# A change to a kernel

A Trainium2 kernel in raw Bass. Each change is traced through the code before it is run; then its result is given, and at the end why.

## The inputs

From the reference program:

~~~python
kernel_name = 'mk_gnn_preln_d2_gnn_r64_66c376'
~~~

The reference program's inputs, by name, type and shape:

~~~text
x: float32 [100000, 48]
src: int32 [25000]
dst: int32 [25000]
edge_attr_32: float32 [25000, 32]
edge_weight: float32 [25000]
L0_gnn_w: float32 [48, 48]
L0_gnn_b: float32 [48]
L1_gnn_W1: float32 [128, 128]
L1_gnn_b1: float32 [128]
L1_gnn_W2: float32 [128, 48]
L1_gnn_b2: float32 [48]
~~~

## The kernel

This version passes the check below.

~~~python
import concourse.bass as bass
from concourse import mybir
from contextlib import ExitStack
N, D, E = 100000, 48, 25000
DE, HID = 32, 128
P = 128
GT = 4
GE = GT * P
NG = -(-E // GE)
SLOTS = 4
AHEAD1, AHEAD2 = 36, 36
ROWS = -(-N // P)
NPAD = ROWS * P
SPARE = GE
TABLE = NPAD + SPARE
CHUNK = 23
NC = ROWS // CHUNK
BESIDE1, BESIDE2 = 2, 3
EPS = 1e-5
def gnn_kernel(nc, x, ids, dst_rows, ew, ea, w, b, w1, b1, w2, b2, out):
    f32, i32 = mybir.dt.float32, mybir.dt.int32
    ALU, ACT, AX = mybir.AluOpType, mybir.ActivationFunctionType, mybir.AxisListType
    assert ROWS % CHUNK == 0 and NC <= AHEAD1 < NG - 2 and NC <= AHEAD2 < NG - 2 and AHEAD1 % SLOTS == AHEAD2 % SLOTS == 0
    table = nc.dram_tensor("table", (TABLE, 2 * D), f32, kind="Internal").ap()
    table_parts = table.rearrange("n (k d) -> (n k) d", k=2)
    x_v = x.rearrange("(p r) d -> p (r d)", p=P)
    table_v = table[0:NPAD, :].rearrange("(p r) d -> p (r d)", p=P)
    table_spare = table[NPAD:TABLE, :].rearrange("(p r) d -> p (r d)", p=P)
    out_v = out[0:NPAD, :].rearrange("(p r) d -> p (r d)", p=P)
    out_spare = out[NPAD:TABLE, :].rearrange("(p r) d -> p (r d)", p=P)
    with ExitStack() as ctx:
        def sb(name, shape, dt=f32):
            return ctx.enter_context(nc.sbuf_tensor(name, shape, dt))
        def sem(name):
            return ctx.enter_context(nc.semaphore(name))
        def slot_sems(name):
            return [sem(f"{name}{s}") for s in range(SLOTS)]
        ident = sb("ident", [P, P])
        earlier = sb("earlier", [P, GE])
        spare_i = sb("spare_i", [P, GT], i32)
        spare = sb("spare", [P, GT])
        w_sb = sb("w_sb", [D + 1, D + 1])
        w1_sb = sb("w1_sb", [P, HID])
        w2_sb = sb("w2_sb", [HID, D])
        b1_sb = sb("b1_sb", [1, HID])
        ones = sb("ones", [1, P])
        b_sb = sb("b_sb", [P, D])
        b2_sb = sb("b2_sb", [P, D])
        eps = sb("eps", [P, 1])
        sum_row_all = sb("sum_row_all", [P, NG * GT], i32)
        row_all = sb("row_all", [P, NG * GT], i32)
        tot_all = sb("tot_all", [P, NG * GT * D])
        count_all = sb("count_all", [P, NG * GT])
        idx = sb("idx", [P, SLOTS, 2 * GT], i32)
        weight = sb("weight", [P, SLOTS, GT])
        dst_row = sb("dst_row", [P, SLOTS, GE], i32)
        dst_col = sb("dst_col", [P, SLOTS, GT])
        raw1 = sb("raw1", [P, SLOTS, GT, D])
        raw2 = sb("raw2", [P, SLOTS, GT, 2, 2 * D])
        x1 = sb("x1", [P, SLOTS, 2 * GT, D])
        cat = sb("cat", [P, SLOTS, GT, 2 * D + DE])
        same = sb("same", [P, 2, GT, GE])
        wh = sb("wh", [P, SLOTS, GT, D + 1])
        xc = sb("xc", [P, SLOTS, 2 * GT, D])
        sq = sb("sq", [P, SLOTS, 2 * GT, D])
        var = sb("var", [P, SLOTS, 2 * GT])
        std = sb("std", [P, SLOTS, 2 * GT])
        sumT = sb("sumT", [P, 2, GE])
        row = sb("row", [P, SLOTS * max(BESIDE1, BESIDE2), GT], i32)
        tot = sb("tot", [P, SLOTS * max(BESIDE1, BESIDE2), GT * D])
        scratch = sb("scratch", [P, GT, GE], mybir.dt.bfloat16)
        n_before = sb("n_before", [P, GT])
        offset = sb("offset", [P, GT])
        lead = sb("lead", [P, GT])
        row_f = sb("row_f", [P, GT])
        total = sb("total", [P, 2 * GT])
        rstd = sb("rstd", [P, 2 * GT])
        scale = sb("scale", [P, GT])
        bias2 = sb("bias2", [P, SLOTS, GT, D])
        catT = sb("catT", [P, GE])
        hid = sb("hid", [P, GT, HID])
        node_rows = sb("node_rows", [P, SLOTS, CHUNK, 2, D])
        x_rows = sb("x_rows", [P, SLOTS, CHUNK, D])
        zero = sb("zero", [P, SPARE // P * 2 * D])
        def bank(name):
            return ctx.enter_context(nc.psum_tensor(name, [P, GE], f32))
        ps_sum = [bank(f"ps_sum{s}") for s in range(2)]
        ps_out = [bank(f"ps_out{s}") for s in range(2)]
        ps_catT = bank("ps_catT")
        ps_hid = bank("ps_hid")
        masks, masks_ready, spare_ready = sem("masks"), sem("masks_ready"), sem("spare_ready")
        consts_loaded, w_loaded, bias_loaded = sem("consts_loaded"), sem("w_loaded"), sem("bias_loaded")
        consts_set, bias_filled = sem("consts_set"), sem("bias_filled")
        zero_ready, spare_stored = sem("zero_ready"), sem("spare_stored")
        vector_step = sem("vector_step")
        pool_turns = sem("pool_turns")
        class Layer:
            def __init__(self, n):
                self.loaded = slot_sems(f"loaded{n}_")
                self.gathered = slot_sems(f"gathered{n}_")
                self.added = sem(f"added{n}")
                self.centred = sem(f"centred{n}")
                self.squared = sem(f"squared{n}")
                self.var_ready = sem(f"var_ready{n}")
                self.std_ready = sem(f"std_ready{n}")
                self.row_ready = sem(f"row_ready{n}")
                self.h_ready = sem(f"h_ready{n}")
                self.summed = sem(f"summed{n}")
                self.sumT_ready = sem(f"sumT_ready{n}")
                self.product = sem(f"product{n}")
                self.tot_ready = sem(f"tot_ready{n}")
                self.staged = sem(f"staged{n}")
        one, two = Layer(1), Layer(2)
        transposed, catT_ready = sem("transposed"), sem("catT_ready")
        hidden, hid_ready = sem("hidden"), sem("hid_ready")
        x_loaded, table_stored = slot_sems("x_loaded"), slot_sems("table_stored")
        x_placed = sem("x_placed")
        rows_loaded, out_stored = slot_sems("rows_loaded"), slot_sems("out_stored")
        out_ready = sem("out_ready")
        def wait(eng, s, value):
            if not isinstance(value, int) or value > 0:
                eng.wait_ge(s, value)
        def steps(eng, start, end, body, turn=SLOTS):
            first = min(end, (start // turn + 1) * turn)
            turns = max(0, end - first) // turn
            for k in range(start, first):
                body(k, k % turn, k // turn)
            if turns:
                with eng.Fori(first // turn, first // turn + turns) as i:
                    for s in range(turn):
                        body(i * turn + s, s, i)
            for k in range(first + turns * turn, end):
                body(k, k % turn, k // turn)
        def phases(eng, body, *flags, cut=0):
            cuts = sorted({0, cut, NG, *(c for f in flags for c in f)})
            for a, z in zip(cuts, cuts[1:]):
                on = [f[0] <= a < f[1] for f in flags]
                steps(eng, a, z, lambda k, s, n: body(k, s, n, *on))
        def full_end(beside):
            return NG if beside < 4 else NG - 2
        def added_beside(ahead, beside):
            return beside * (full_end(beside) - ahead)
        def begun(g, back=1):
            return not isinstance(g, int) or g >= back
        block = ctx.enter_context(nc.Block())
        @block.sync
        def _(sp):
            sp.dma_start(b_sb[:, :], b.partition_broadcast(P)).then_inc(bias_loaded, 16)
            def load_x(c, s, n):
                wait(sp, x_placed, c - SLOTS + 1)
                sp.dma_start(x_rows[:, s, :, :].rearrange("p r d -> p (r d)"), x_v[:, bass.ts(c, CHUNK * D)])\
                    .then_inc(x_loaded[s], 16)
            def load1(g, s, n):
                wait(sp, one.h_ready, g - SLOTS + 1)
                sp.dma_start(idx[:, s, :], ids[:, bass.ts(g, 2 * GT)]).then_inc(one.loaded[s], 16)
                sp.dma_start(dst_row[:, s, :], dst_rows[bass.ts(g, GE)].partition_broadcast(P)).then_inc(one.loaded[s], 16)
                sp.dma_start(weight[:, s, :], ew[:, bass.ts(g, GT)]).then_inc(one.loaded[s], 16)
            def load_both(g, s, n, with_x=True):
                load1(g, s, n)
                if with_x:
                    load_x(g, s, n)
            for g in range(SLOTS):
                load_both(g, g, 0)
            sp.dma_start(b2_sb[:, :], b2.partition_broadcast(P)).then_inc(consts_loaded, 16)
            sp.dma_start(w1_sb[:, :], w1).then_inc(consts_loaded, 16)
            sp.dma_start(w2_sb[:, :], w2).then_inc(consts_loaded, 16)
            sp.dma_start(b1_sb[:, :], b1.rearrange("(a n) -> a n", a=1)).then_inc(consts_loaded, 16)
            sp.wait_ge(masks_ready, 1)
            sp.dma_start(w_sb[0:D, 0:D], w).then_inc(w_loaded, 16)
            steps(sp, SLOTS, NC, load_both)
            steps(sp, NC, NG, lambda g, s, n: load_both(g, s, n, False))
            def load2(g, s, n):
                wait(sp, two.h_ready, g - SLOTS + 1)
                wait(sp, transposed, g - SLOTS + 1)
                sp.dma_start(idx[:, s, :], ids[:, bass.ts(g, 2 * GT)]).then_inc(two.loaded[s], 16)
                sp.dma_start(dst_row[:, s, :], dst_rows[bass.ts(g, GE)].partition_broadcast(P)).then_inc(two.loaded[s], 16)
                sp.dma_start(cat[:, s, :, 2 * D:], ea[:, bass.ts(g, GT), :]).then_inc(two.loaded[s], 16)
            def load_rows(c, s, n):
                wait(sp, out_ready, c - SLOTS + 1)
                sp.dma_start(node_rows[:, s, :, :, :].rearrange("p r k d -> p (r k d)"),
                             table_v[:, bass.ts(c, CHUNK * 2 * D)]).then_inc(rows_loaded[s], 16)
            def load2_rows(g, s, n, with_rows):
                load2(g, s, n)
                if with_rows:
                    load_rows(g, s, n)
            sp.wait_ge(one.added, 16 * GT * NG)
            phases(sp, load2_rows, (0, NC))
            sp.wait_ge(two.added, 16 * GT * NG)
            for s in range(SLOTS):
                sp.wait_ge(out_stored[s], 16 * len(range(s, NC, SLOTS)))
            sp.wait_ge(spare_stored, 32)
        @block.gpsimd
        def _(pool):
            nc.gpsimd.memset(ident[:, :], 0.0).then_inc(masks, 1)
            nc.gpsimd.memset(earlier[:, :], 1.0).then_inc(masks, 1)
            pool.wait_ge(masks, 2)
            nc.gpsimd.affine_select(out=ident[:, :], in_=ident[:, :], compare_op=ALU.not_equal, fill=1.0,
                                    base=0, pattern=[[-1, P]], channel_multiplier=1).then_inc(masks, 1)
            nc.gpsimd.affine_select(out=earlier[:, :], in_=earlier[:, :], compare_op=ALU.is_gt, fill=0.0,
                                    base=GE - P, pattern=[[-1, GE]], channel_multiplier=1).then_inc(masks, 1)
            pool.wait_ge(masks, 4)
            nc.gpsimd.tensor_copy(w_sb[:, :], ident[0:D + 1, 0:D + 1]).then_inc(masks_ready, 1)
            nc.gpsimd.iota(spare_i[:, :], pattern=[[P, GT]], base=NPAD, channel_multiplier=1).then_inc(spare_ready, 1)
            def gather(source, to, s, column, done):
                pool.indirect_dma_start(to, None, source, bass.IndirectOffsetOnAxis(ap=idx[:, s, column:column + 1], axis=0),
                                        bounds_check=NPAD - 1, oob_is_err=False).then_inc(done, 16)
            def gather1(g, s, n, tiles):
                pool.wait_ge(one.loaded[s], 48 * (n + 1))
                pool.sem_inc(pool_turns, 1)
                for t in tiles:
                    gather(x, raw1[:, s, t, :], s, t, one.gathered[s])
            def gather2(g, s, n, tiles):
                pool.wait_ge(two.loaded[s], 48 * (n + 1))
                pool.sem_inc(pool_turns, 1)
                for t in tiles:
                    gather(table, raw2[:, s, t, 0, :], s, GT + t, two.gathered[s])
                    gather(table, raw2[:, s, t, 1, :], s, t, two.gathered[s])
            def add(to, layer, g, o):
                pool.wait_ge(layer.staged, g + 1)
                wait(pool, layer.added, g * (16 * GT))
                pool.sem_inc(pool_turns, 1)
                for t in range(GT):
                    pool.indirect_dma_start(to, bass.IndirectOffsetOnAxis(ap=row[:, o, t:t + 1], axis=0),
                                            tot[:, o, t * D:(t + 1) * D], None, compute_op=ALU.add).then_inc(layer.added, 16)
            def run_layer(to, layer, gather_group, ahead, beside, start_ready):
                steps(pool, 0, ahead, lambda g, s, n: gather_group(g, s, n, range(GT)))
                start_ready()
                def gather_and_add(k, s, n):
                    for q in range(beside):
                        gather_group(k, s, n, range(q * GT // beside, (q + 1) * GT // beside))
                        add(to, layer, k * beside + (q - beside * ahead), beside * s + q)
                steps(pool, ahead, full_end(beside), gather_and_add)
                g = added_beside(ahead, beside)
                for k in range(full_end(beside), NG):
                    gather_group(k, k % SLOTS, k // SLOTS, range(GT))
                    add(to, layer, g, g % (SLOTS * beside))
                    g += 1
                steps(pool, g, NG, lambda g, o, n: add(to, layer, g, o), turn=SLOTS * beside)
            def table_ready():
                for s in range(SLOTS):
                    pool.wait_ge(table_stored[s], 16 * len(range(s, NC, SLOTS)))
                pool.wait_ge(spare_stored, 32)
            def out_started():
                for s in range(SLOTS):
                    pool.wait_ge(out_stored[s], 16 * len(range(s, NC, SLOTS)))
            run_layer(table_parts, one, gather1, AHEAD1, BESIDE1, table_ready)
            pool.wait_ge(one.added, 16 * GT * NG)
            run_layer(out, two, gather2, AHEAD2, BESIDE2, out_started)
        @block.vector
        def _(dve):
            nc.vector.memset(ones[:, :], 1.0).then_inc(consts_set, 1)
            nc.vector.memset(eps[:, :], EPS).then_inc(consts_set, 1)
            nc.vector.memset(wh[:, :, :, D:D + 1], 1.0).then_inc(consts_set, 1)
            nc.vector.memset(zero[:, :], 0.0).then_inc(zero_ready, 1)
            dve.wait_ge(bias_loaded, 16)
            for s in range(SLOTS):
                nc.vector.tensor_copy(node_rows[:, s, :, 1, :], b_sb[:, :].unsqueeze(1).broadcast_to([P, CHUNK, D]))\
                    .then_inc(bias_filled, 1)
            dve.wait_ge(spare_ready, 1)
            nc.vector.tensor_copy(spare[:, :], spare_i[:, :]).then_inc(consts_set, 1)
            dve.wait_ge(consts_set, 4)
            dve.wait_ge(masks, 4)
            def over_features(a):
                return a.unsqueeze(2).broadcast_to([P, a.shape[1], D])
            def chain(base):
                count = [0]
                def link(instruction):
                    instruction.then_inc(vector_step, 1)
                    count[0] += 1
                    dve.wait_ge(vector_step, base + count[0])
                return link, count
            def compare(s):
                for t in range(GT):
                    last = nc.vector.tensor_scalar(same[:, s % 2, t, :], dst_row[:, s, :], dst_col[:, s, t:t + 1], None, ALU.is_equal)
                return last
            def centre(layer, s, rows, link):
                count = rows.shape[1]
                link(nc.vector.tensor_reduce(total[:, 0:count], rows, AX.X, ALU.add))
                nc.vector.scalar_tensor_tensor(out=xc[:, s, 0:count, :], in0=over_features(total[:, 0:count]), scalar=-1.0 / D,
                                               in1=rows, op0=ALU.mult, op1=ALU.add).then_inc(layer.centred, 1)
            LINKS1 = 8
            def group1(g, s, n):
                link, links = chain(g * LINKS1)
                dve.wait_ge(one.loaded[s], 48 * (n + 1))
                link(nc.vector.tensor_copy(dst_col[:, s, :], idx[:, s, GT:2 * GT]))
                dve.wait_ge(one.gathered[s], 16 * GT * (n + 1))
                centre(one, s, raw1[:, s, :, :], link)
                wait(dve, one.summed, g - 1)
                compare(s)
                for t in range(GT):
                    last = nc.vector.scalar_tensor_tensor(
                        out=scratch[:, t, 0:(t + 1) * P], in0=dst_row[:, s, 0:(t + 1) * P], scalar=dst_col[:, s, t:t + 1],
                        in1=earlier[:, GE - (t + 1) * P:GE], op0=ALU.is_equal, op1=ALU.mult, accum_out=n_before[:, t:t + 1])
                dve.wait_ge(one.squared, g + 1)
                nc.vector.tensor_reduce(var[:, s, 0:GT], sq[:, s, 0:GT, :], AX.X, ALU.add).then_inc(one.var_ready, 1)
                link(last)
                link(nc.vector.tensor_tensor(offset[:, :], dst_col[:, s, :], spare[:, :], ALU.subtract))
                link(nc.vector.scalar_tensor_tensor(out=lead[:, :], in0=n_before[:, :], scalar=0.0, in1=offset[:, :],
                                                    op0=ALU.is_equal, op1=ALU.mult))
                link(nc.vector.tensor_tensor(row_f[:, :], lead[:, :], spare[:, :], ALU.add))
                nc.vector.tensor_copy(row_all[:, bass.ts(g, GT)], row_f[:, :])
                nc.vector.tensor_scalar(sum_row_all[:, bass.ts(g, GT)], row_f[:, :], 2.0, 1.0, ALU.mult, ALU.add)\
                    .then_inc(one.row_ready, 1)
                dve.wait_ge(one.std_ready, g + 1)
                link(nc.vector.reciprocal(rstd[:, 0:GT], std[:, s, 0:GT]))
                link(nc.vector.tensor_tensor(scale[:, :], rstd[:, 0:GT], weight[:, s, :], ALU.mult))
                nc.vector.scalar_tensor_tensor(out=wh[:, s, :, 0:D], in0=xc[:, s, 0:GT, :], scalar=0.0,
                                               in1=over_features(scale[:, :]), op0=ALU.max, op1=ALU.mult).then_inc(one.h_ready, 1)
                assert links[0] == LINKS1, links
            steps(dve, 0, NG, group1)
            dve.wait_ge(consts_loaded, 64)
            def total2(g, s, link):
                link(nc.vector.tensor_tensor(bias2[:, s, :, :], b2_sb[:, :].unsqueeze(1).broadcast_to([P, GT, D]),
                                             over_features(count_all[:, bass.ts(g, GT)]), ALU.mult))
                dve.wait_ge(two.product, g + 1)
                nc.vector.tensor_tensor(tot_all[:, bass.ts(g, GT * D)], ps_out[s % 2][:, 0:GT * D],
                                        bias2[:, s, :, :].rearrange("p t d -> p (t d)"), ALU.add).then_inc(two.tot_ready, 1)
            LINKS2 = 5
            def group2(g, s, n):
                link, links = chain(g * LINKS2 + NG * LINKS1)
                dve.wait_ge(two.loaded[s], 48 * (n + 1))
                link(nc.vector.tensor_copy(dst_col[:, s, :], idx[:, s, GT:2 * GT]))
                dve.wait_ge(two.gathered[s], 32 * GT * (n + 1))
                parts = raw2[:, s, :, :, :].rearrange("p t k d -> p (t k) d")
                link(nc.vector.scalar_tensor_tensor(out=x1[:, s, :, :], in0=parts[:, :, D:2 * D], scalar=0.0,
                                                    in1=parts[:, :, 0:D], op0=ALU.max, op1=ALU.add))
                centre(two, s, x1[:, s, :, :], link)
                wait(dve, two.summed, g - 1)
                compare(s)
                dve.wait_ge(two.squared, g + 1)
                nc.vector.tensor_reduce(var[:, s, :], sq[:, s, :, :], AX.X, ALU.add).then_inc(two.var_ready, 1)
                if begun(g, 2):
                    total2(g - 2, (s - 2) % SLOTS, link)
                else:
                    link(nc.vector.memset(scratch[:, 0, 0:1], 0.0))
                dve.wait_ge(two.std_ready, g + 1)
                link(nc.vector.reciprocal(rstd[:, :], std[:, s, :]))
                for k in range(2):
                    scales = rstd[:, :].rearrange("p (t k) -> p k t", k=2)[:, k, :]
                    last = nc.vector.scalar_tensor_tensor(
                        out=cat[:, s, :, k * D:(k + 1) * D], in0=xc[:, s, :, :].rearrange("p (t k) d -> p k t d", k=2)[:, k, :, :],
                        scalar=0.0, in1=over_features(scales), op0=ALU.max, op1=ALU.mult)
                last.then_inc(two.h_ready, 1)
                assert links[0] == LINKS2, links
            def start_out(c, s, n):
                dve.wait_ge(rows_loaded[s], (n + 1) * 16)
                wait(dve, out_stored[s], n * 16)
                nc.vector.scalar_tensor_tensor(out=x_rows[:, s, :, :], in0=node_rows[:, s, :, 1, :], scalar=0.0,
                                               in1=node_rows[:, s, :, 0, :], op0=ALU.max, op1=ALU.add).then_inc(out_ready, 1)
            def group2_rows(g, s, n, with_rows):
                group2(g, s, n)
                if with_rows:
                    start_out(g, s, n)
            phases(dve, group2_rows, (0, NC))
            link, _ = chain(NG * (LINKS1 + LINKS2))
            for g in (NG - 2, NG - 1):
                total2(g, g % SLOTS, link)
        @block.scalar
        def _(act):
            act.wait_ge(zero_ready, 1)
            act.dma_start(out_spare, zero[:, 0:SPARE // P * D]).then_inc(spare_stored, 16)
            act.dma_start(table_spare, zero[:, :]).then_inc(spare_stored, 16)
            act.wait_ge(consts_set, 4)
            def square(layer, g, s, count):
                act.wait_ge(layer.centred, g + 1)
                nc.scalar.activation(sq[:, s, 0:count, :], xc[:, s, 0:count, :], ACT.Square).then_inc(layer.squared, 1)
            def root(layer, g, s, count):
                act.wait_ge(layer.var_ready, g + 1)
                nc.scalar.activation(std[:, s, 0:count], var[:, s, 0:count], ACT.Sqrt, scale=1.0 / D, bias=eps[:, :])\
                    .then_inc(layer.std_ready, 1)
            def sums(layer, g, s, height):
                act.wait_ge(layer.summed, g + 1)
                wait(act, layer.product, g - 1)
                nc.scalar.activation(sumT[0:height, s % 2, :], ps_sum[s % 2][0:height, :], ACT.Copy).then_inc(layer.sumT_ready, 1)
            def total1(g, s):
                act.wait_ge(one.product, g + 1)
                product = ps_out[s % 2][:, 0:GT * (D + 1)].rearrange("p (t d) -> p t d", t=GT)
                nc.scalar.activation(count_all[:, bass.ts(g, GT)], product[:, :, D], ACT.Copy)
                nc.scalar.activation(tot_all[:, bass.ts(g, GT * D)].rearrange("p (t d) -> p t d", t=GT), product[:, :, 0:D],
                                     ACT.Copy).then_inc(one.tot_ready, 1)
            def stage(layer, rows, g, o, places):
                act.wait_ge(layer.tot_ready, g + 1)
                act.wait_ge(one.row_ready, g + 1)
                wait(act, layer.added, (g - places + 1) * (16 * GT))
                nc.scalar.activation(row[:, o, :], rows[:, bass.ts(g, GT)], ACT.Copy)
                nc.scalar.activation(tot[:, o, :], tot_all[:, bass.ts(g, GT * D)], ACT.Copy).then_inc(layer.staged, 1)
            def stage_some(layer, rows, k, s, ahead, beside):
                for q in range(beside):
                    stage(layer, rows, k * beside + (q + beside * (2 - ahead)), beside * ((s + 2) % SLOTS) + q, SLOTS * beside)
            def stage_rest(layer, rows, ahead, beside):
                steps(act, added_beside(ahead, beside), NG, lambda g, o, n: stage(layer, rows, g, o, SLOTS * beside),
                      turn=SLOTS * beside)
            def place_x(c, s, n):
                act.wait_ge(x_loaded[s], (n + 1) * 16)
                wait(act, table_stored[s], n * 16)
                nc.scalar.activation(node_rows[:, s, :, 0, :], x_rows[:, s, :, :], ACT.Copy).then_inc(x_placed, 1)
                act.wait_ge(x_placed, c + 1)
                act.dma_start(table_v[:, bass.ts(c, CHUNK * 2 * D)], node_rows[:, s, :, :, :].rearrange("p r k d -> p (r k d)"))\
                    .then_inc(table_stored[s], 16)
            def group1(g, s, n, with_x, with_stage):
                square(one, g, s, GT)
                root(one, g, s, GT)
                if with_x:
                    place_x(g, s, n)
                if begun(g):
                    sums(one, g - 1, (s - 1) % SLOTS, D + 1)
                if begun(g, 2):
                    total1(g - 2, (s - 2) % SLOTS)
                if with_stage:
                    stage_some(one, sum_row_all, g, s, AHEAD1, BESIDE1)
            act.wait_ge(bias_filled, SLOTS)
            phases(act, group1, (0, NC), (AHEAD1 - 2, full_end(BESIDE1) - 2), cut=AHEAD1)
            total1(NG - 2, (NG - 2) % SLOTS)
            sums(one, NG - 1, (NG - 1) % SLOTS, D + 1)
            total1(NG - 1, (NG - 1) % SLOTS)
            stage_rest(one, sum_row_all, AHEAD1, BESIDE1)
            def group2(g, s, n, with_rows, with_stage):
                square(two, g, s, 2 * GT)
                root(two, g, s, 2 * GT)
                act.wait_ge(transposed, g + 1)
                nc.scalar.activation(catT[:, :], ps_catT[:, :], ACT.Copy).then_inc(catT_ready, 1)
                if begun(g):
                    sums(two, g - 1, (s - 1) % SLOTS, P)
                act.wait_ge(hidden, g + 1)
                nc.scalar.activation(hid[:, :, :].rearrange("p t d -> p (t d)"), ps_hid[:, :], ACT.Relu).then_inc(hid_ready, 1)
                if with_rows:
                    store_out(g, s, n)
                if with_stage:
                    stage_some(two, row_all, g, s, AHEAD2, BESIDE2)
            def store_out(c, s, n):
                act.wait_ge(out_ready, c + 1)
                act.dma_start(out_v[:, bass.ts(c, CHUNK * D)], x_rows[:, s, :, :].rearrange("p r d -> p (r d)"))\
                    .then_inc(out_stored[s], 16)
            phases(act, group2, (0, NC), (AHEAD2 - 2, full_end(BESIDE2) - 2), cut=AHEAD2)
            sums(two, NG - 1, (NG - 1) % SLOTS, P)
            stage_rest(two, row_all, AHEAD2, BESIDE2)
        @block.tensor
        def _(pe):
            pe.wait_ge(masks, 4)
            pe.wait_ge(consts_set, 4)
            pe.wait_ge(consts_loaded, 64)
            pe.wait_ge(w_loaded, 16)
            def tile(t, width=P):
                return slice(t * width, (t + 1) * width)
            def node_sums(layer, g, s, left, height):
                for t in range(GT):
                    last = nc.tensor.matmul(ps_sum[s % 2][0:height, :], left[:, t, :], same[:, s % 2, t, :],
                                            start=t == 0, stop=t == GT - 1)
                last.then_inc(layer.summed, 1)
            def product(layer, g, s, right, height, width):
                pe.wait_ge(layer.sumT_ready, g + 1)
                wait(pe, layer.tot_ready, g - 1)
                for t in range(GT):
                    last = nc.tensor.matmul(ps_out[s % 2][:, tile(t, width)], sumT[0:height, s % 2, tile(t)], right,
                                            start=True, stop=True)
                last.then_inc(layer.product, 1)
            def group1(g, s, n):
                pe.wait_ge(one.h_ready, g + 1)
                node_sums(one, g, s, wh[:, s, :, :], D + 1)
                if begun(g):
                    product(one, g - 1, (s - 1) % SLOTS, w_sb[:, :], D + 1, D + 1)
            steps(pe, 0, NG, group1)
            product(one, NG - 1, (NG - 1) % SLOTS, w_sb[:, :], D + 1, D + 1)
            def group2(g, s, n):
                pe.wait_ge(two.h_ready, g + 1)
                for t in range(GT):
                    last = nc.tensor.transpose(ps_catT[:, tile(t)], cat[:, s, t, :], ident[:, :])
                last.then_inc(transposed, 1)
                pe.wait_ge(catT_ready, g + 1)
                for t in range(GT):
                    nc.tensor.matmul(ps_hid[:, tile(t)], catT[:, tile(t)], w1_sb[:, :], start=True, stop=False)
                    last = nc.tensor.matmul(ps_hid[:, tile(t)], ones[:, :], b1_sb[:, :], start=False, stop=True)
                last.then_inc(hidden, 1)
                if begun(g):
                    product(two, g - 1, (s - 1) % SLOTS, w2_sb[:, :], HID, D)
                pe.wait_ge(hid_ready, g + 1)
                node_sums(two, g, s, hid, P)
            steps(pe, 0, NG, group2)
            product(two, NG - 1, (NG - 1) % SLOTS, w2_sb[:, :], HID, D)
def kernel(x, src, dst, edge_attr_32, edge_weight, L0_gnn_w, L0_gnn_b, L1_gnn_W1, L1_gnn_b1, L1_gnn_W2, L1_gnn_b2):
    import numpy as np
    import concourse.bacc as bacc
    from concourse.bass_utils import run_bass_kernel_spmd
    pad = NG * GE - E
    def tiles(a, fill):
        a = np.asarray(a)
        a = np.concatenate([a, np.full((pad,) + a.shape[1:], fill, a.dtype)])
        return np.ascontiguousarray(a.reshape((NG * GT, P) + a.shape[1:]).swapaxes(0, 1))
    src_t, dst_t = (tiles(a, fill).reshape(P, NG, GT) for a, fill in ((src, 0), (dst, N)))
    arrays = {
        "x": np.concatenate([np.asarray(x), np.zeros((NPAD - N, D), np.float32)]),
        "ids": np.ascontiguousarray(np.stack([src_t, dst_t], 2)).reshape(P, NG * 2 * GT),
        "dst_rows": np.concatenate([np.asarray(dst), np.full(pad, N, np.asarray(dst).dtype)]),
        "ew": tiles(edge_weight, 0),
        "ea": tiles(edge_attr_32, 0),
        "w": np.asarray(L0_gnn_w), "b": np.asarray(L0_gnn_b),
        "w1": np.asarray(L1_gnn_W1), "b1": np.asarray(L1_gnn_b1),
        "w2": np.asarray(L1_gnn_W2), "b2": np.asarray(L1_gnn_b2),
    }
    nc = bacc.Bacc("TRN2", target_bir_lowering=False, num_devices=1)
    args = {k: nc.dram_tensor(f"in_{k}", a.shape, mybir.dt.from_np(a.dtype), kind="ExternalInput").ap()
            for k, a in arrays.items()}
    out = nc.dram_tensor("out_rows", (TABLE, D), mybir.dt.float32, kind="ExternalOutput").ap()
    gnn_kernel(nc, **args, out=out)
    r = run_bass_kernel_spmd(nc, [{f"in_{k}": a for k, a in arrays.items()}], core_ids=[0])
    return r.results[0]["out_rows"][:N]
~~~

## The check

Each version is built for the chip and then run in the instruction-level simulator with its race detector on. The run must end, and the outputs must be finite and agree with the reference within bounds. A version can fail by a data race, a semaphore race, a deadlock, NaN or inf, wrong values, a read of memory that it has not written, or a refusal by the build. The simulator fills memory that was never written with NaN and refuses most reads of bytes that still belong to an earlier tile. The race detector takes semaphore waits and drains, with what follows from them, as order. Queue order serves between TensorE's matmuls and transposes, except in the row-tile case below; on another engine it does not order a compute instruction's write after an earlier compute instruction's read, whatever the distance. It also counts as data races, when nothing orders them, two engines on one PSUM bank and 32-partition quadrant, reads included; two matmuls from different row tiles of one tiling mode into one bank and quadrant; and two Pool instructions in which different Q7 cores both read or both write the same 16 partitions, the cores being counted from each operand's start partition. A wait on an engine's compute instruction covers its earlier compute instructions. Most reads of SBUF or PSUM bytes last written under another tensor's name are refused, padding included.

## Change 1, to the kernel above

~~~diff
--- before.py
+++ after.py
@@ -15,7 +15,7 @@
 TABLE = NPAD + SPARE
 CHUNK = 23
 NC = ROWS // CHUNK
-BESIDE1, BESIDE2 = 2, 3
+BESIDE1, BESIDE2 = 2, 4
 EPS = 1e-5
 def gnn_kernel(nc, x, ids, dst_rows, ew, ea, w, b, w1, b1, w2, b2, out):
     f32, i32 = mybir.dt.float32, mybir.dt.int32
~~~

### Trace

1. One hunk: `BESIDE1, BESIDE2 = 2, 4`. It touches `row` and `tot` (12 places become 16), `full_end(BESIDE2)`, the tile ranges of layer two's gathers, the group numbers of `add` and `stage_some` in layer two, and the modulus `SLOTS * beside`. The semaphores concerned are `two.staged`, `two.added` and `two.tot_ready`. Layer one keeps 2 beside, hence 8 places.

2. Constants. NG = ceil(25000/512) = 49, ROWS = 782, NC = 34, and the assertion holds with 34 <= 36 < 47. `full_end(4)` = NG-2 = 47; it was 49 with 3. `added_beside(36, 4)` = 4*11 = 44.

3. Space. `tot` is 16*192*4 = 12288 bytes per partition, up 3072, and `row` is 256, up 64. The large tensors are `tot_all` 37632, `node_rows` 35328, `x_rows` 17664, `same` 16384, `raw2` 12288, `dst_row` and `cat` 8192 each, and `x1`, `xc`, `sq` 6144 each. With all the others the sum is about 197700 bytes, against about 208 KiB (212992) that the Trainium skill's SBUF page gives as usable. About 15 KB remain, so there is no space refusal.

4. Gathers. `range(q * GT // beside, (q + 1) * GT // beside)` gives {0},{1},{2},{3}: every tile once. `two.gathered[s]` still gains 8*16 = 128 per group, which matches `32 * GT * (n + 1)`.

5. Places. Do the stager and the adder agree? At k = 34, s = 2, the scalar engine uses `beside * ((s + 2) % SLOTS) + q` = 0..3 for groups 4*34+q-136 = 0..3. Pool at k = 36, s = 0 adds groups 0..3 from places 0..3. At k = 38 the stager is at groups 16..19, in places 0..3 again, and waits for `two.added` >= (g-15)*64, so 64 for group 16, which is the add of group 0. The tail gives group 44 place 12 and group 45 place 13, then 46..48 use places 14, 15, 0. The numbering is consistent.

6. Can the stager wait for a total not yet made? `stage` has `act.wait_ge(layer.tot_ready, g + 1)`. In layer two, `tot_ready` is raised by the vector engine in `total2(g - 2, ...)` inside `group2(g)`, so after vector group k the count is k-1, and the newest total is k-2.
First trip, k = 34: groups 0..3 need counts up to 4, and 33 is reachable.
Middle trip, k = 40: groups 24..27 need 28, and 39 is reachable.
k = 43: groups 36..39 need 40, and 42 is reachable.
Last trip: the flag is `(AHEAD2 - 2, full_end(BESIDE2) - 2)` = (34, 45), so k = 44 is included. Groups are 176+q-136 = 40..43. Group 43 needs `two.tot_ready` >= 44, but vector group 44 ends with 43.

7. Could vector group 45 supply the 44th? Its `total2(43)` comes after `dve.wait_ge(two.squared, g + 1)`, that is 46. The 46th increment is `square(two, 45, ...)` on the scalar engine, issued at the start of `group2(45)`, after all of `group2(44)` including `stage` of group 43. The scalar engine's stream is halted at that `wait_ge`. The vector engine waits for squared 46, the scalar engine for tot_ready 44: a closed cycle.

8. Is another source of `two.tot_ready` present? Only `total2` raises it; the last two calls, after `phases`, come later still. The old value closes it the other way: with 3 beside, k = 46 stages up to 3*12+2 = 38 and needs 39, with 45 reachable.

9. Does an earlier place fail? The stage of group 43 also waits for `two.added` >= 28*64, the add of group 27, which Pool issues at k = 42; that k needs only loads and staging already available. `row_ready` of layer one is complete. Pool adds remain chained by `wait(pool, layer.added, g * (16 * GT))`, so adds do not overlap. Pool reads of `row` and `tot` follow `staged`, and rewrites follow `added`. No race appears before k = 44, and Pool eventually stops at k = 46, q = 3, waiting for `staged` 44.

10. Weighing: the build has room and every operand shape stays legal. Layer one runs as before. Layer two is expected to halt with the scalar engine at trip 44, staging group 43, and the vector engine at group 45. The cycle depends on no schedule, so a hang is forecast.

Verdict before the run: it deadlocks (chance of passing: 3 in 100).

### Result

The version deadlocked.

~~~text
DeadlockException: Deadlock detected!
simulate(): machine quiescent with 41 timeline(s) still parked — deadlock:
  core 0 I-2702: parked on SemWait { wait: SyncWait { sync_type: semaphore, id: 151, ant_name: Some("staged2"), wait_mode: sem_ge_imm, wait_value: Some(44), wait_reg: None }, receive_overhead_ns: 8 }
  core 0 I-3822: parked on SemWait { wait: SyncWait { sync_type: semaphore, id: 142, ant_name: Some("squared2"), wait_mode: sem_ge_reg, wait_value: None, wait_reg: Some("DVE_tmp_3819") }, receive_overhead_ns: 7 }
  core 0 I-5223: parked on SemWait { wait: SyncWait { sync_type: semaphore, id: 150, ant_name: Some("tot_ready2"), wait_mode: sem_ge_imm, wait_value: Some(44), wait_reg: None }, receive_overhead_ns: 4 }
  core 0 I-5553: parked on SemWait { wait: SyncWait { sync_type: semaphore, id: 146, ant_name: Some("h_ready2"), wait_mode: sem_ge_reg, wait_value: None, wait_reg: Some("PE_tmp_5550") }, receive_overhead_ns: 29 }
[cut]
~~~

## Trying a fix

Steps 6 and 7 found it: scalar is parked on `tot_ready2` 44, vector on `squared2`, and Pool on `staged2` 44, as step 9 says. Raising `AHEAD2` starts staging later. Pool's tail at k = 47 must also stop waiting for `stage_rest`, so `full_end` returns NG.

~~~diff
--- before.py
+++ after.py
@@ -9,5 +9,5 @@
 NG = -(-E // GE)
 SLOTS = 4
-AHEAD1, AHEAD2 = 36, 36
+AHEAD1, AHEAD2 = 36, 40
 ROWS = -(-N // P)
 NPAD = ROWS * P
@@ -138,5 +138,5 @@
                 steps(eng, a, z, lambda k, s, n: body(k, s, n, *on))
         def full_end(beside):
-            return NG if beside < 4 else NG - 2
+            return NG
         def added_beside(ahead, beside):
             return beside * (full_end(beside) - ahead)
~~~

Layer two now stages in trips 38 to 46. The last, group 35, needs `two.tot_ready` 36, with 45 reachable. Otherwise Pool's add at k = 47 would precede the gather of group 48 that `stage_rest` depends on; now every add through k = 48 is staged two trips earlier. The assertion holds with 40, places still agree modulo 16, and no tensor grows. The changed loop splits are the remaining risk, a small one. Chance of passing: 90 in 100.

The patched version passed the check.

The run confirms that the two hunks together pass; neither was tested alone, and the patched version was not run on a chip. By the code the patch cures the fault and keeps four beside. It gives up some overlap: layer two starts adding after 40 gathered groups, and places 36 adds beside gathers, where change 1 as written has 44 in its loop and 2 in its tail, and the kernel before it has 39. For the tail, gathering groups 47 and 48 before the two adds there in `run_layer` would also serve by the code; that was not run.

## Why change 1 failed

The deciding rule is in the code: at scalar trip k the last staged group must not exceed k-2, since `total2(g - 2, ...)` makes totals two trips late. With 4 beside and 36 ahead, 4k-133 <= k-2 holds only to k = 43; with 40 ahead, 4k-149 <= k-2 holds to k = 49. The 3 beside protected these lines before: 3k-100 <= k-2 also holds to k = 49, beyond the last staging trip.

A second rule is read from the code; no run showed it alone: an add placed before the last gather must not need a total staged only by `stage_rest`. With 3 beside, `full_end` returned NG and left no such tail.

A chip would hang too (not run): the cycle consists of the program's own semaphore waits.

The trace in hindsight. The forecast was right, by the true cause: steps 6 and 7 decided it, and both hold. The message confirms `tot_ready2` at 44 and step 9's Pool stop at `staged` 44; the register value of the `squared2` wait is not printed, so 46 rests on the code. That no race appears earlier is consistent with the deadlock being reported, but a complete run of this version does not exist. Step 5 followed the tail's places but not its order: by the code, Pool's add of group 44 at k = 47 would wait for `stage_rest`, which comes after scalar group 48, whose gather Pool issues only later. The patched version mends that too.

To carry over. When a change raises how many groups are staged per trip of a software pipeline, compare the newest staged group with the newest total its producer can have made, at the last staging trip as well as the first, and follow what the producer waits for next. Then follow the tail: work that waits for the end of the pipeline must not stand before what feeds that end.
